# A change to a kernel

A Trainium2 kernel in Tile for eight cores. Each change is traced through the code before it is run; then its result is given, and at the end why.

## The inputs

From the reference program:

~~~python
kernel_name = 'mk_adaln_attn_ffn_d1_seqx_r4_66250a'
~~~

The reference program's inputs, by name, type and shape, before any split over the cores:

~~~text
x: bfloat16 [32, 256, 256]
cond_8: bfloat16 [32, 8]
L0_cond_W_base: bfloat16 [256, 256]
L0_cond_b_base: bfloat16 [256]
L0_cond_As: bfloat16 [8, 16, 256]
L0_cond_Bs: bfloat16 [8, 256, 16]
L0_attn_Wq: bfloat16 [256, 256]
L0_attn_Wk: bfloat16 [256, 256]
L0_attn_Wv: bfloat16 [256, 256]
L0_attn_Wb: bfloat16 [16, 256]
L0_attn_Wo: bfloat16 [256, 256]
L0_attn_conv_q: bfloat16 [256, 4]
L0_attn_conv_k: bfloat16 [256, 4]
L0_attn_conv_v: bfloat16 [256, 4]
L0_attn_o_norm_w: bfloat16 [16]
L0_cond2_weight: bfloat16 [8, 256, 256]
L0_cond2_mask: bfloat16 [256, 256]
L0_cond2_bias: bfloat16 [256]
L0_ffn_W_fc: bfloat16 [1024, 256]
L0_ffn_W_proj: bfloat16 [256, 1024]
~~~

## The kernel

This version passes the check below. Parts that the changes do not touch are left out, as marked.

~~~python
import numpy as np
import concourse.bass as bass
import concourse.tile as tile
from concourse import mybir
from concourse.replica_groups import PhysicalAddress, get_dma_mask_from_physical, logical_to_physical_core_id
F32 = mybir.dt.float32
BF = mybir.dt.bfloat16
ACT = mybir.ActivationFunctionType
ALU = mybir.AluOpType
AX = mybir.AxisListType
def input_shard_spec():
    ax = ("core_a", "core_b", "hbm")
# ... lines 13 to 15 left out
    for _ in range(5):
# ... lines 17 to 23 left out
        for _ in range(80):
# ... lines 25 to 31 left out
def _sign_bias(th):
    t = np.float32(th)
    up = t if t > th else np.nextafter(t, np.float32(np.inf))
    return -float(np.float32(2.0) * up - np.spacing(t))
def _const_table():
    p = np.arange(128)
    ident = np.eye(128)
    ones = (p[:, None] // 16 == p[None, :] // 16).astype(np.float64)
    ist = (p[:, None] % 16 == np.arange(16)[None, :]).astype(np.float64)
    tri = (np.arange(16)[None, :] >= p[:, None] % 16).astype(np.float64)
    eye16 = np.broadcast_to(np.eye(16).reshape(1, 256), (128, 256))
    sel = (np.arange(128)[None, :] // 16 == p[:, None]).astype(np.float64)
    sel16 = (np.arange(256)[None, :] // 16 == p[:, None]).astype(np.float64)
    ind = np.concatenate([(p[:, None] // 16 + 8 * j == np.arange(16)[None, :]) for j in range(2)], axis=1).astype(np.float64)
# ... lines 46 to 52 stand in the diff
    dst = PhysicalAddress.from_phys(dst_phys, node_id=arm.node_id_4)
    return dst.pnc, dst.rid, get_dma_mask_from_physical(src.phys, dst_phys)
def _route_from(arm, base, r):
    a = logical_to_physical_core_id(base % 128 + r, arm.node_id_4, trn_type="TRN2")
    b = logical_to_physical_core_id(base % 128, arm.node_id_4, trn_type="TRN2")
    return get_dma_mask_from_physical(a, b)
def kernel(tc, ins, outs):
    nc = tc.nc
    NG, NB = 2, 2
    NN = 2 * NB
    out = outs[0]
    V, S, P, T, D = nc.vector, nc.scalar, nc.gpsimd, nc.tensor, nc.sync
    table = nc.inline_tensor(_const_table(), name="consts_tbl")
    from contextlib import ExitStack
    with ExitStack() as es:
        cp = es.enter_context(tc.sbuf_pool(name="cp", bufs=1))
# ... lines 69 to 74 stand in the diff
        P.dma_start(cst[:], table[:, :])
        ident, ones16 = cst[:, 0:128], cst[:, 128:256]
        ist, tri = cst[:, 256:272], cst[:, 272:288]
        sel8, rep16 = cst[0:8, 544:672], cst[0:16, 672:800]
        sel16 = cst[0:16, 800:1056]
        ind = cst[:, 1056:1088].rearrange("p (a h) -> p a h", a=2)
        ident5, identh = cst[:, 1088:1216], cst[:, 1216:1344]
        eye16 = cst[:, 288:544].rearrange("p (j t) -> p j t", j=16)
        xn = cp.tile([128, 8, 256], BF, name="xn")
        xsrc = ins["x"][:, :, :].rearrange("b (l p) c -> p (b l) c", p=128)
        D.dma_start(xn[:, 0:4, :], xsrc[:, 0:4, :])
        early0 = cp.tile([128, 8192], BF, name="early0", tag="exB1")
# ... lines 87 to 93 left out
        def ld_rows(key, eng, rows, which=0):
# ... lines 95 to 99 left out
        as_n = carve(0, 256)
        S.dma_start(as_n, ins["L0_cond_As"][:, :, :].flatten_outer_dims())
        wb_n = ld_rows("L0_cond_W_base", S, 256)
        bs_n = carve(0, 256).rearrange("p (n e r) -> p n e r", n=2, e=8)
        for ot in range(2):
# ... lines 105 to 108 left out
        bias2 = cp.tile([128, 2], BF, name="bias2")
        onw = cp.tile([16, 1], BF, name="onw")
        wbeta_n = cp.tile([16, 256], BF, name="wbeta_n")
        cv = cp.tile([128, 3, 2, 4], BF, name="cv")
        with nc.allow_non_contiguous_dma("small parameter loads"):
# ... lines 114 to 116 left out
            wk_n = ld_rows("L0_attn_Wk", D, 256)
            D.dma_start(wbeta_n[:], ins["L0_attn_Wb"][:, :])
            for j, kk in ((2, "v"), (0, "q")):
                D.dma_start(cv[:, j], ins["L0_attn_conv_" + kk][:, :].rearrange("(n p) k -> p n k", p=128))
            D.dma_start(xn[:, 4:8, :], xsrc[:, 4:8, :])
            wv_n = ld_rows("L0_attn_Wv", D, 256)
            wq_n = ld_rows("L0_attn_Wq", D, 256)
        wo_n = ld_rows("L0_attn_Wo", D, 256)
        mask_n = ld_rows("L0_cond2_mask", D, 256)
        w2_n = carve(1, 4096).rearrange("p (g n c) -> p g n c", g=8, n=2)
        for g in range(8):
            D.dma_start(w2_n[:, g], ins["L0_cond2_weight"][g, :, :].rearrange("(n p) c -> p n c", p=128))
        wfc_n = ld_rows("L0_ffn_W_fc", D, 1024)
        wpj_n = ld_rows("L0_ffn_W_proj", D, 256)
        def zeroed(tag):
# ... lines 132 to 138 stand in the diff
            P.dma_start(onw[:], ins["L0_attn_o_norm_w"][:].unsqueeze(1))
        kqis = []
        for gi in range(NG):
# ... lines 142 to 153 stand in the diff
        for k in range(5):
            V.memset(thb[:, k:k + 1], _sign_bias(lif[k]))
        pc_ = bank("pc_")
# ... lines 157 to 162 stand in the diff
                pt = ps.tile([128, 8, 128], BF, name="tp", tag="mm")
                for j, a in enumerate(bl):
                    T.transpose(pt[:, j, :], a, ident)
                if act and scale is None:
                    S.copy(dst_view(i0, i0 + len(bl)), pt[:, 0:len(bl), :])
                elif scale is None:
                    V.tensor_copy(dst_view(i0, i0 + len(bl)), pt[:, 0:len(bl), :])
                else:
                    V.tensor_scalar(dst_view(i0, i0 + len(bl)), pt[:, 0:len(bl), :], scale, None, op0=ALU.mult)
        xT = cp.tile([128, 2, 4, 256], BF, name="xT")
        def do_xT(gi):
            for ct in range(2):
                pt = ps.tile([128, 4, 128], BF, name="tp", tag="mm")
                for j in range(4):
                    T.transpose(pt[:, j, :], xn[:, gi * 4 + j, ct * 128:(ct + 1) * 128], ident)
                V.tensor_copy(xT[:, ct, gi * 2:gi * 2 + 2, :].rearrange("p b l -> p (b l)"), pt[:].rearrange("p a b -> p (a b)"))
        def wT(name, nat, nrow, ncol, scale=None, act=False):
            t = cp.tile([128, ncol // 128, nrow], BF, name=name)
            R, C = nrow // 128, ncol // 128
# ... lines 182 to 198 stand in the diff
                    T.matmul(pb[:], nat[:, ot, ct * 128:(ct + 1) * 128], dg[:, ot].rearrange("p k o -> p (k o)"), start=True, stop=True)
                    if ct:
# ... lines 201 to 246 stand in the diff
            b0 = gi * NB
            pm = bank()
            for ct in range(2):
                T.matmul(pm[:], asT[:, ct, :], xT[:, ct, b0:b0 + NB, :].rearrange("p b l -> p (b l)"), start=(ct == 0), stop=(ct == 1))
# ... lines 251 to 256 stand in the diff
                ph = bank()
                for ct in range(2):
# ... lines 259 to 274 stand in the diff
                V.tensor_tensor(k2[:], ku[:, ht].rearrange("p b l -> p (b l)"), ku[:, ht].rearrange("p b l -> p (b l)"), op=ALU.mult)
                T.matmul(pk[0:16, :], ind[:, ht, :], k2[:], start=(ht == 0), stop=(ht == 1))
            yield
            ss = gp.tile([16, 512], F32, name="ss", tag="ln", bufs=2)
            V.tensor_scalar(ss[:], pk[0:16, :], 1e-12, None, op0=ALU.max)
# ... lines 280 to 298 stand in the diff
            for ct in range(2):
                for k in range(4):
                    T.matmul(pc[:], wtap[j][:, ct, k, ht * 128:(ht + 1) * 128], g["hT"][:, ct, :, k:k + 256], start=(n == 0), stop=(n == 7))
                    n += 1
            S.activation(dst, pc[:].rearrange("p (b l) -> p b l", b=NB), ACT.Silu)
        def stage_vv(gi):
            g = st[gi]
            vT = gp.tile([128, 2, NB, 256], BF, name="vT", tag=f"s3v{gi}" if False else f"s4{gi}")
            for ht in range(2):
                conv(g, 2, ht, vT[:, ht])
            P.tensor_tensor(vT[:].rearrange("p n b l -> p (n b l)"), vT[:].rearrange("p n b l -> p (n b l)"), g["rb"][:].rearrange("p n b l -> p (n b l)"), op=ALU.mult)
            g["vT"] = vT
        def stage_qq(gi):
            g = st[gi]
# ... lines 313 to 331 stand in the diff
                            src.rearrange("p (g x) -> p g x", x=16)[:, g0:g1].unsqueeze(2).to_broadcast([128, n, 8, 16]),
                            ones16.rearrange("p (h x) -> p h x", x=16).unsqueeze(1).to_broadcast([128, n, 8, 16]), op=ALU.mult)
        def kf(gi, a):
# ... lines 335 to 341 stand in the diff
            kall = g["kqi"][:].rearrange("p a n b l -> p a (n b l)")
            gc = gp.tile([128, 16, NN, 16], BF, name="gc", tag=f"s1{gi}")
            kc = gp.tile([128, 16, NN, 16], BF, name="kc", tag=f"s10{gi}")
            for i4 in range(4):
                pg = bank()
                for i in range(4):
                    for n in range(NN):
                        grp = n * 16 + i4 * 4 + i
                        o0 = (i * NN + n) * 32
                        T.matmul(pg[:, o0:o0 + 32], A[:, grp, :], kall[:, 0:2, grp * 16:grp * 16 + 16], start=True, stop=True)
                pf = pg[:].rearrange("p (g a t) -> p g a t", a=2, t=16)
                sl = slice(i4 * 4, i4 * 4 + 4)
                if gi == 0:
                    V.tensor_scalar(gc[:, sl].rearrange("p i n t -> p (i n) t"), pf[:, :, 0, :], -1.0, None, op0=ALU.mult)
# ... lines 356 to 362 stand in the diff
            for h in range(8):
                D.dma_start(gii[16 * h:16 * h + 16].rearrange("i s n t -> i s (n t)"), dg_[h].rearrange("s i x -> i s x"))
            g["gii"] = gii
        def stage_qk(gi):
            g = st[gi]
            A = exA[gi]
            qf = kf(gi, 2)
            qc = gp.tile([128, 16, NN, 16], BF, name="qc", tag=f"s5{gi}")
            for half in range(2):
                pg = bank()
# ... lines 373 to 388 stand in the diff
            vc = gp.tile([128, 16, NN, 16], BF, name="vc", tag=f"s10{gi}")
            for half in range(2):
                pv_ = bank()
                for q in range(32):
                    i, n = half * 8 + q // NN, q % NN
                    T.matmul(pv_[:, q * 16:q * 16 + 16], B[:, n * 16 + i, :], ist, start=True, stop=True)
                S.copy(vc[:, half * 8:half * 8 + 8].rearrange("p i n t -> p (i n t)"), pv_[:])
# ... lines 396 to 404 stand in the diff
                V.tensor_tensor(pv, an[:, t, :, 0:t].unsqueeze(1).to_broadcast([128, t, NN, t]), tt[:, 0:t, :, 0:t], op=ALU.mult)
# ... lines 406 to 419 stand in the diff
                sl = slice(16 * h, 16 * h + 16)
                D.dma_start(B[sl, :, sl], dt_[h].rearrange("s i (n t) -> s (i n) t", t=16))
            g["tcp"] = tcp
        def stage_w(gi):
            g = st[gi]
            B, C = exps[gi]
            tcp, vc = g["tcp"], g["vc"]
            wc = gp.tile([128, 16, NN, 16], BF, name="wc", tag=f"s1{gi}")
            for half in range(2):
                pw = bank()
                for q in range(32):
                    i, n = half * 8 + q // NN, q % NN
                    T.matmul(pw[:, q * 16:q * 16 + 16], C[:, i * NN + n, :], tcp[:, i, n, :], start=True, stop=True)
                if gi == 0:
# ... lines 434 to 440 stand in the diff
                pw = bank()
                for q in range(32):
                    i, n = half * 8 + q // NN, q % NN
                    T.matmul(pw[:, q * 16:q * 16 + 16], B[:, i * NN + n, :], vc[:, i, n, :], start=True, stop=True)
                if gi == 0:
                    S.copy(u0[:, half * 8:half * 8 + 8].rearrange("p i n t -> p (i n t)"), pw[:])
                else:
                    V.tensor_copy(u0[:, half * 8:half * 8 + 8].rearrange("p i n t -> p (i n t)"), pw[:])
            g["u0"] = u0
        def stage_scan(gi):
            g = st[gi]
            A = exA[gi]
            B, C = exps[gi]
            cut = CUT * NN
            u0 = g["u0"]
            uc = gp.tile([128, 16, NN, 16], BF, name="uc", tag=f"s7{gi}")
            sc = gp.tile([128, 16, NN, 16], BF, name="sc", tag=f"s8{gi}")
            P.memset(sc[:, 0], 0.0)
            g["uc"], g["sc"] = uc, sc
            pS = bank("pS")[:, 0:NN * 16]
            for i in range(16):
                if i:
                    pU = bank("pU")[:, 0:NN * 16]
                    uf = u0[:, i].rearrange("p n t -> p (n t)")
                    for n in range(NN):
                        T.matmul(pU[:, n * 16:n * 16 + 16], A[:, i * NN + n, :], sc[:, i, n, :], start=(gi != 0 or n == 0), stop=(gi != 0), skip_group_check=(gi == 0))
                    if gi == 0:
                        T.matmul(pU, ident, uf, start=False, stop=True, skip_group_check=True)
                        S.copy(uc[:, i].rearrange("p n t -> p (n t)"), pU)
                    else:
# ... lines 471 to 477 stand in the diff
                        T.matmul(pS[:, n * 16:n * 16 + 16], C[:, i * NN + n, :], ui[:, n, :], start=(i == 0 and n == 0), stop=(i == 14), skip_group_check=True)
                    if gi == 0:
                        S.copy(sc[:, i + 1].rearrange("p n t -> p (n t)"), pS)
                    else:
                        V.tensor_copy(sc[:, i + 1].rearrange("p n t -> p (n t)"), pS)
# ... lines 483 to 492 stand in the diff
            g = st[gi]
            A, E = exps[gi]
            kqi, qc, eps = g["kqi"], g["qc"], g["eps"]
            b0 = gi * NB
            onT = gp.tile([128, 2, 512], BF, name="onT", tag=f"s9{gi}")
            ocs = []
            pm = bank()
            for ht in range(2):
                po = bank()
                for b in range(NB):
                    n = ht * NB + b
                    for i in range(16):
                        o0 = b * 256 + i * 16
# ... lines 506 to 522 stand in the diff
                V.tensor_tensor(onT[:, ht, :], pb[:], ocs[ht][:], op=ALU.mult)
            yield
            x2T = gp.tile([128, 2, NB, 256], BF, name="x2T", tag=f"s11{gi}")
            woT = w["woT"]
            for ct in range(2):
                px = bank()
                for ht in range(2):
                    T.matmul(px[:], woT[:, ht, ct * 128:(ct + 1) * 128], onT[:, ht, :], start=(ht == 0), stop=False)
                T.matmul(px[:], ident, xT[:, ct, b0:b0 + NB, :].rearrange("p b l -> p (b l)"), start=False, stop=True)
                S.copy(x2T[:, ct].rearrange("p b l -> p (b l)"), px[:])
                yield
            h2 = gp.tile([128, 2, NB, 256], BF, name="h2", tag=f"s12{gi}")
            wbot = w["wbot"]
            for ot in range(2):
                ph = bank()
                for b in range(NB):
                    for tt in range(2):
# ... lines 540 to 546 stand in the diff
                for ct in range(2):
                    T.matmul(pf[:], w["wfcT"][:, ct, f * 128:(f + 1) * 128], h2[:, ct].rearrange("p b l -> p (b l)"), start=(ct == 0), stop=(ct == 1))
                r = gp.tile([128, 512], BF, name="r", tag="sq", bufs=2)
                S.activation(r[:], pf[:], ACT.Relu)
                V.tensor_tensor(hf(f), r[:], r[:], op=ALU.mult)
                yield
            ob = gp.tile([128, 4, 256], BF, name="ob", tag=f"s5{gi}")
            g["ob"] = ob
            for j2 in range(2):
                py = bank()
# ... lines 557 to 562 left out
                for jj in range(2):
                    j = j2 * 2 + jj
                    sl = slice(jj * 256, (jj + 1) * 256)
                    for ht in range(2):
                        T.matmul(pa[:, sl], onT[:, ht, j * 128:(j + 1) * 128], w["wo5"][:, ht, :], start=(jj == 0 and ht == 0), stop=False, skip_group_check=True)
                T.matmul(pa[:], ident5, xn[:, gi * 4 + j2 * 2:gi * 4 + j2 * 2 + 2, :].rearrange("p a c -> p (a c)"), start=False, stop=False, skip_group_check=True)
                for k in range(5):
                    mk = gp.tile([128, 512], BF, name="mk", tag="mk", bufs=3)
                    if k in (1, 3):
                        S.activation(mk[:], py[:], ACT.Sign, scale=2.0, bias=thb[:, k:k + 1])
                        T.matmul(pa[:], identh, mk[:], start=False, stop=False, skip_group_check=True)
                    else:
                        V.tensor_scalar(mk[:], py[:], lif[k], None, op0=ALU.is_gt)
                        T.matmul(pa[:], ident, mk[:], start=False, stop=(k == 4), skip_group_check=True)
# ... lines 577 to 583 stand in the diff
            a0, a1 = hf_ * 2, hf_ * 2 + 2
            sem = cc.sems[gi * 2 + hf_]
            D.dma_start(ov[:, 0, gi * 4 + a0:gi * 4 + a1, :], ob[:, a0:a1])
            for arm in tc.SwitchCoreId([mybir.EngineType.Pool], n=NARM):
                rank = arm.logical % 8
                base = arm.logical - rank
                if rank:
                    pid_, rid_, mask = _route(arm, base)
                    cc.remote_dma(land[:, rank - 1, a0:a1].rearrange("p a c -> p (a c)"), ob[:, a0:a1].rearrange("p a c -> p (a c)"),
                                  remote_sem=sem, pid=pid_, routing_id=rid_, dma_engine_mask=mask)
                else:
                    if gi == 0 and hf_ == 0:
                        cc.wait_entry_barrier(synchronizes=[t[:] for t in lands])
                    cc.wait_inc(sem, sum(bin(_route_from(arm, base, r)).count("1") for r in range(1, 8)), acquire=[land[:, :, a0:a1]])
                    for a in range(a0, a1):
                        P.dma_start(ov[:, 1:8, gi * 4 + a, :], land[:, :, a, :])
        def run(gen):
            for _ in gen:
                pass
        def weave(main, side, n):
# ... lines 604 to 648 stand in the diff
~~~

## The check

Each version is built for the chip and then run in the instruction-level simulator with its race detector on. The run must end, and the outputs must be finite and agree with the reference within bounds. A version can fail by a data race, a semaphore race, a deadlock, NaN or inf, wrong values, a read of memory that it has not written, or a refusal by the build. The simulator fills memory that was never written with NaN and refuses most reads of bytes that still belong to an earlier tile. Tile gives a tile its slot at its first write; tiles of one tag take their slots in the order in which the code first writes them, while other ready work may be reordered; a deadlock over slots is found when the kernel is built.

## Change 1, to the kernel above

~~~diff
--- before.py
+++ after.py
@@ -46,7 +46,7 @@
     rep = (np.arange(128)[None, :] % 16 == p[:, None]).astype(np.float64)
     return np.concatenate([ident, ones, ist, tri, eye16, sel, rep, sel16, ind, 5.0 * ident, 0.5 * ident], axis=1).astype(np.float32)
 NARM = 512
-CUT = 10
+CUT = 11
 def _route(arm, base):
     src = arm.pa
     dst_phys = logical_to_physical_core_id(base % 128, arm.node_id_4, trn_type="TRN2")
@@ -69,6 +69,9 @@
         gp = es.enter_context(tc.sbuf_pool(name="gp", bufs=1))
         ps = es.enter_context(tc.psum_pool(name="ps", bufs=8))
         dp = es.enter_context(tc.tile_pool(name="dp", bufs=2, space=bass.MemorySpace.DRAM if hasattr(bass, "MemorySpace") else bass.MemoryType.DRAM))
+        ENG = mybir.EngineType
+        order = ExitStack()
+        order.enter_context(tc.manual_schedule(engines={ENG.PE, ENG.Activation, ENG.DVE, ENG.SP, ENG.Pool}))
         def bank(name="mm", dt=F32, w=512):
             return ps.tile([128, w], dt, name=name, tag="mm")
         cst = cp.tile([128, 1344], BF, name="cst")
@@ -132,7 +135,6 @@
             t = cp.tile([128, 64, 128], BF, name="ex" + tag, tag="ex" + tag)
             P.memset(t[:].rearrange("p a b -> p (a b)").bitcast(F32), 0.0)
             return t
-        exA0 = zeroed("A0")
         with nc.allow_non_contiguous_dma("small parameter loads"):
             P.dma_start(y_bc[:], ins["cond_8"][:, :].flatten().unsqueeze(0).to_broadcast([128, 32]))
             P.dma_start(bias2[:], ins["L0_cond2_bias"][:].rearrange("(n p) -> p n", p=128))
@@ -142,12 +144,13 @@
             t = gp.tile([128, 3, 2, NB, 256], BF, name="kqi", tag=f"kqi{gi}")
             P.tensor_copy(t[:, 1].rearrange("p n b (i s) -> p (n b i) s", s=16), ist.unsqueeze(1).to_broadcast([128, 64, 16]))
             kqis.append(t)
-        exA = [exA0, zeroed("A1")]
-        exps = [[zeroed("B0"), zeroed("C0")], None]
-        small = cp.tile([128, 16], F32, name="small")
+        exA = [cp.tile([128, 64, 128], BF, name=f"exA{gi}", tag=f"exA{gi}") for gi in range(NG)]
+        exps = [[zeroed("B0"), zeroed("C0")], [None, None]]
+        small = cp.tile([128, 24], F32, name="small")
         cond2x, bb32, b232, onw32 = small[:, 0:4], small[:, 4:6], small[:, 6:8], small[:, 8:9]
         half_, p2 = small[:, 9:10], small[:, 10:11]
         thb = small[:, 11:16]
+        bmask = small[:, 16:24]
         V.memset(half_, 0.50000006)
         V.memset(p2, 0.2)
         lif = _lif_thresholds()
@@ -157,6 +160,7 @@
         T.matmul(pc_[:, 0:4], sel8, cond_n[:], start=True, stop=True)
         V.tensor_scalar(cond2x, pc_[:, 0:4], 2.0, None, op0=ALU.mult)
         V.tensor_copy(bb32, bbase[:])
+        V.tensor_copy(bmask, ones16[:, ::16])
         def transposes(dst_view, blocks, scale=None, act=False):
             for i0 in range(0, len(blocks), 8):
                 bl = blocks[i0:i0 + 8]
@@ -182,17 +186,16 @@
             flat = t[:].rearrange("p c (r q) -> p (c r) q", q=128)
             transposes(lambda a, b: flat[:, a:b, :], [nat[:, r, c * 128:(c + 1) * 128] for c in range(C) for r in range(R)], scale, act)
             return t
-        do_xT(0)
-        asT = wT("asT", as_n.unsqueeze(1), 128, 256)
-        wbT = wT("wbT", wb_n, 256, 256)
-        bsT = wT("bsT", bs_n.rearrange("p n e r -> p n (e r)"), 256, 128)
         wtap = {}
-        def make_tap(j, nat):
+        def make_dg(j):
             dg = gp.tile([128, 2, 4, 128], BF, name=f"dg{j}", tag=("s120", "s121", "s80")[j])
             V.tensor_tensor(dg[:].rearrange("p a k o -> p (a k) o"),
                             cv[:, j].rearrange("p a k -> p (a k)").unsqueeze(2).to_broadcast([128, 8, 128]),
                             ident.unsqueeze(1).to_broadcast([128, 8, 128]), op=ALU.mult)
+            return dg
+        def make_tap(j, nat, dg):
             t = cp.tile([128, 2, 4, 256], BF, name=f"wtap{j}", tag=f"wtap{j}")
+            wtap[j] = t
             for ot in range(2):
                 for ct in range(2):
                     pb = bank()
@@ -201,46 +204,54 @@
                         S.copy(t[:, ct, :, ot * 128:(ot + 1) * 128], pb[:].rearrange("p (k o) -> p k o", k=4))
                     else:
                         V.tensor_copy(t[:, ct, :, ot * 128:(ot + 1) * 128], pb[:].rearrange("p (k o) -> p k o", k=4))
-            wtap[j] = t
-        make_tap(1, wk_n)
+        dg1 = make_dg(1)
         wbetaT = cp.tile([128, 2, 16], BF, name="wbetaT")
-        pt = ps.tile([128, 2, 16], BF, name="tp", tag="mm")
-        for ct in range(2):
-            T.transpose(pt[:, ct, :], wbeta_n[:, ct * 128:(ct + 1) * 128], cst[0:16, 0:16])
-        V.tensor_copy(wbetaT[:], pt[:])
+        def make_beta():
+            pt = ps.tile([128, 2, 16], BF, name="tp", tag="mm")
+            for ct in range(2):
+                T.transpose(pt[:, ct, :], wbeta_n[:, ct * 128:(ct + 1) * 128], cst[0:16, 0:16])
+            V.tensor_copy(wbetaT[:], pt[:])
+        do_xT(0)
+        asT = wT("asT", as_n.unsqueeze(1), 128, 256)
+        wbT = wT("wbT", wb_n, 256, 256)
+        bsT = wT("bsT", bs_n.rearrange("p n e r -> p n (e r)"), 256, 128)
         w = {}
-        def late_weights():
-            V.tensor_copy(b232, bias2[:])
-            po_ = bank("po_")
-            T.matmul(po_[:, 0:1], rep16, onw[:], start=True, stop=True)
-            V.tensor_copy(onw32, po_[:, 0:1])
+        def late_dy():
             dy = carve(1, 4096).rearrange("p (g b o) -> p g b o", g=8, b=4)
             yv = y_bc[:].rearrange("p (b g) -> p b g", g=8)
             for g in range(8):
                 P.tensor_tensor(dy[:, g], yv[:, :, g].unsqueeze(2).to_broadcast([128, 4, 128]),
                                 ident.unsqueeze(1).to_broadcast([128, 4, 128]), op=ALU.mult)
+            w["dy"] = dy
+        def late_small():
+            V.tensor_copy(b232, bias2[:])
+            po_ = bank("po_")
+            T.matmul(po_[:, 0:1], rep16, onw[:], start=True, stop=True)
+            V.tensor_copy(onw32, po_[:, 0:1])
+        def late_wo():
             w["maskT"] = wT("maskT", mask_n, 256, 256, act=True)
-            yield
-            w["wfcT"] = wT("wfcT", wfc_n, 1024, 256, act=True)
-            yield
-            w["wpjT"] = wT("wpjT", wpj_n, 256, 1024, act=True)
-            yield
+            t = cp.tile([128, 2, 256], BF, name="woT")
+            pt = ps.tile([128, 4, 128], BF, name="tp", tag="mm")
+            for c in range(2):
+                for r in range(2):
+                    T.transpose(pt[:, c * 2 + r, :], wo_n[:, r, c * 128:(c + 1) * 128], ident)
+            S.activation(t[:].rearrange("p c q -> p (c q)"), pt[:].rearrange("p a q -> p (a q)"), ACT.Copy, scale=onw32)
+            w["woT"] = t
+            wo5 = cp.tile([128, 2, 256], BF, name="wo5")
+            P.tensor_scalar(wo5[:], t[:], 5.0, None, op0=ALU.mult)
+            w["wo5"] = wo5
+        def late_wbot():
             wbot = cp.tile([128, 2, 4, 256], BF, name="wbot")
             w["wbot"] = wbot
             for tt in range(2):
                 for ot in range(2):
                     pb = bank()
                     for g in range(8):
-                        T.matmul(pb[:], w2_n[:, g, ot, tt * 128:(tt + 1) * 128], dy[:, g].rearrange("p b o -> p (b o)"), start=(g == 0), stop=(g == 7))
+                        T.matmul(pb[:], w2_n[:, g, ot, tt * 128:(tt + 1) * 128], w["dy"][:, g].rearrange("p b o -> p (b o)"), start=(g == 0), stop=(g == 7))
                     wr = gp.tile([128, 512], F32, name="wr", tag="ln", bufs=2)
                     S.copy(wr[:], pb[:])
                     P.tensor_tensor(wbot[:, tt, :, ot * 128:(ot + 1) * 128], wr[:].rearrange("p (b o) -> p b o", b=4),
                                     w["maskT"][:, tt, ot * 128:(ot + 1) * 128].unsqueeze(1).to_broadcast([128, 4, 128]), op=ALU.mult)
-                    yield
-            w["woT"] = wT("woT", wo_n, 256, 256, scale=onw32)
-            wo5 = cp.tile([128, 2, 256], BF, name="wo5")
-            P.tensor_scalar(wo5[:], w["woT"][:], 5.0, None, op0=ALU.mult)
-            w["wo5"] = wo5
         st = [dict() for _ in range(NG)]
         def stage_qkv(gi):
             g = st[gi]
@@ -251,6 +262,7 @@
             ms = gp.tile([128, NB, 256], BF, name="ms", tag=f"s11{gi}")
             for b in range(NB):
                 S.activation(ms[:, b, :], pm[:, b * 256:(b + 1) * 256], ACT.Copy, scale=cond2x[:, b0 + b:b0 + b + 1])
+            yield
             hT = gp.tile([128, 2, NB, 259], BF, name="hT", tag=f"s3{gi}")
             V.memset(hT[:, :, :, 0:3], 0.0)
             for ot in range(2):
@@ -259,16 +271,18 @@
                     T.matmul(ph[:], wbT[:, ct, ot * 128:(ot + 1) * 128], xT[:, ct, b0:b0 + NB, :].rearrange("p b l -> p (b l)"), start=(ct == 0), stop=False)
                 T.matmul(ph[:], bsT[:, 0, ot * 128:(ot + 1) * 128], ms[:].rearrange("p b l -> p (b l)"), start=False, stop=True)
                 V.tensor_scalar(hT[:, ot, :, 3:259], ph[:].rearrange("p (b l) -> p b l", b=NB), bb32[:, ot:ot + 1], None, op0=ALU.add)
+            yield
             pbt = bank()
             for ct in range(2):
                 T.matmul(pbt[0:16, :], wbetaT[:, ct, :], hT[:, ct, :, 3:259], start=(ct == 0), stop=(ct == 1))
-            th = gp.tile([16, 512], F32, name="th", tag="ln", bufs=2)
+            th = gp.tile([16, 512], F32, name="th", tag=f"th{gi}", bufs=1)
             S.activation(th[:], pbt[0:16, :], ACT.Tanh, scale=0.5)
             kqi = kqis[gi]
             g["kqi"], g["hT"] = kqi, hT
             ku = gp.tile([128, 2, NB, 256], BF, name="ku", tag=f"s1{gi}")
             for ht in range(2):
                 conv(g, 1, ht, ku[:, ht])
+            yield
             pk = bank()
             for ht in range(2):
                 k2 = gp.tile([128, 512], BF, name="k2", tag="sq", bufs=2)
@@ -280,19 +294,22 @@
             S.activation(th[:], th[:], ACT.Ln, scale=0.5, bias=half_[0:16, :])
             S.activation(ss[:], ss[:], ACT.Ln)
             V.tensor_tensor(ss[:], ss[:], th[:], op=ALU.subtract)
-            sb = gp.tile([16, 2, 512], BF, name="sb", tag="sb", bufs=1)
+            sb = gp.tile([16, 2, 512], BF, name="sb", tag="sb", bufs=2)
             S.activation(sb[:, 1, :], ss[:], ACT.Exp, scale=-0.5)
             S.activation(sb[:, 0, :], th[:], ACT.Exp, scale=0.5)
+            yield
             rb = gp.tile([128, 2, NB, 256], BF, name="rb", tag=f"s5{gi}")
             for ht in range(2):
                 pb = bank()
                 T.matmul(pb[:], sel16[:, ht * 128:(ht + 1) * 128], sb[:, 1, :], start=True, stop=True)
                 V.tensor_tensor(kqi[:, 0, ht].rearrange("p b l -> p (b l)"), pb[:], ku[:, ht].rearrange("p b l -> p (b l)"), op=ALU.mult)
+            yield
             for ht in range(2):
                 pb = bank()
                 T.matmul(pb[:], sel16[:, ht * 128:(ht + 1) * 128], sb[:, 0, :], start=True, stop=True)
                 S.copy(rb[:, ht].rearrange("p b l -> p (b l)"), pb[:])
             g["rb"] = rb
+            yield
         def conv(g, j, ht, dst):
             pc = bank()
             n = 0
@@ -313,19 +330,24 @@
             kqi = g["kqi"]
             for ht in range(2):
                 conv(g, 0, ht, kqi[:, 2, ht])
+            yield
             eps = gp.tile([16, 512], F32, name="eps", tag=f"s6{gi}")
             pq = bank()
             for ht in range(2):
                 q2 = gp.tile([128, 512], BF, name="q2", tag="sq", bufs=2)
                 P.tensor_tensor(q2[:], kqi[:, 2, ht].rearrange("p b l -> p (b l)"), kqi[:, 2, ht].rearrange("p b l -> p (b l)"), op=ALU.mult)
                 T.matmul(pq[0:16, :], ind[:, ht, :], q2[:], start=(ht == 0), stop=(ht == 1))
+            yield
             V.tensor_scalar(eps[:], pq[0:16, :], 16e-6 * 16.0, 1.6e-17 * 16.0, op0=ALU.mult, op1=ALU.max)
             g["eps"] = eps
-        def expand(dst, src, g0=0, g1=64):
+        def expand(dst, src, g0=0, g1=64, eng=D):
             sv = src.rearrange("p (g x) -> p g x", x=16)
             for h in range(8):
                 sl = slice(16 * h, 16 * h + 16)
-                D.dma_start(dst[sl, g0:g1, sl], sv[sl, g0:g1])
+                eng.dma_start(dst[sl, g0:g1, sl], sv[sl, g0:g1])
+        def expand_m(dst, src):
+            for h in range(8):
+                V.tensor_scalar(dst[:, :, 16 * h:16 * h + 16], src.rearrange("p (g x) -> p g x", x=16), bmask[:, h:h + 1], None, op0=ALU.mult)
         def expand_v(dst, src, g0, g1):
             n = g1 - g0
             V.tensor_tensor(dst[:, g0:g1, :].rearrange("p g (h x) -> p g h x", x=16),
@@ -335,7 +357,7 @@
             return st[gi]["kqi"][:, a].rearrange("p n b l -> p (n b l)")
         def stage_e1(gi):
             g = st[gi]
-            expand(exA[gi], kf(gi, 0))
+            expand_m(exA[gi], kf(gi, 0))
         def stage_g(gi):
             g = st[gi]
             A = exA[gi]
@@ -356,7 +378,10 @@
                 else:
                     S.mul(gc[:, sl].rearrange("p i n t -> p (i n) t"), pf[:, :, 0, :], -1.0)
                 S.copy(kc[:, sl].rearrange("p i n t -> p (i n) t"), pf[:, :, 1, :])
-            g["kc"] = kc
+            g["kc"], g["gc"] = kc, gc
+        def stage_gd(gi):
+            g = st[gi]
+            gc = g["gc"]
             gii = gp.tile([128, 16, NN, 16], BF, name="gii", tag=f"s7{gi}")
             dg_ = dp.tile([8, 16, 16, 64], BF, name="dg_", tag="dg_")
             D.dma_start(dg_[:].rearrange("h s i x -> (h s) (i x)"), gc[:].rearrange("p i n t -> p (i n t)"))
@@ -373,16 +398,15 @@
                 for q in range(32):
                     grp = (q % NN) * 16 + half * 8 + q // NN
                     T.matmul(pg[:, q * 16:q * 16 + 16], A[:, grp, :], qf[:, grp * 16:grp * 16 + 16], start=True, stop=True)
+                yield
                 V.tensor_tensor(qc[:, half * 8:half * 8 + 8].rearrange("p i n t -> p (i n) t"), pg[:].rearrange("p (g t) -> p g t", t=16), tri.unsqueeze(1).to_broadcast([128, 32, 16]), op=ALU.mult)
             g["qc"] = qc
         def stage_e2(gi):
             g = st[gi]
-            if exps[gi] is None:
-                exps[gi] = [zeroed("B1"), zeroed("C1")]
             B, C = exps[gi]
             expand(B, g["vT"][:].rearrange("p n b l -> p (n b l)"))
         def stage_e3(gi):
-            expand(exps[gi][1], st[gi]["kc"][:].rearrange("p i n t -> p (i n t)"))
+            expand(exps[gi][1], st[gi]["kc"][:].rearrange("p i n t -> p (i n t)"), eng=(S if gi == 0 else D))
         def stage_v(gi):
             g = st[gi]
             B, C = exps[gi]
@@ -396,9 +420,7 @@
             g["vc"] = vc
         def stage_sub_a(gi):
             g = st[gi]
-            an = g["gii"]
-            tt = gp.tile([128, 16, NN, 16], BF, name="tt", tag=f"s9{gi}")
-            P.tensor_copy(tt[:], eye16.unsqueeze(2).to_broadcast([128, 16, NN, 16]))
+            an, tt = g["gii"], g["tt"]
             for t in range(1, 16):
                 pr = gp.tile([128, 15 * NN * 15], BF, name="pr", tag="pr")
                 pv = pr[:, 0:t * NN * t].rearrange("p (j n s) -> p j n s", j=t, n=NN)
@@ -406,14 +428,17 @@
                 with nc.allow_low_precision("bf16 inverse entries"):
                     V.tensor_reduce(tt[:, 0:t, :, t], pv, axis=AX.X, op=ALU.add)
                 yield
-            g["tt"] = tt
+        def stage_tt(gi):
+            tt = gp.tile([128, 16, NN, 16], BF, name="tt", tag=f"s9{gi}")
+            P.tensor_copy(tt[:], eye16.unsqueeze(2).to_broadcast([128, 16, NN, 16]))
+            st[gi]["tt"] = tt
         def stage_sub_b(gi):
             g = st[gi]
             tt = g["tt"]
             tcp = gp.tile([128, 16, NN, 16], BF, name="tcp", tag=f"s4{gi}")
             dt_ = dp.tile([8, 16, 16, 64], BF, name="dt_", tag="dt_")
             for h in range(8):
-                D.dma_start(dt_[h].rearrange("s i x -> i s x"), tt[16 * h:16 * h + 16].rearrange("i s n t -> i s (n t)"))
+                (S if (gi == 0 and h % 2) else D).dma_start(dt_[h].rearrange("s i x -> i s x"), tt[16 * h:16 * h + 16].rearrange("i s n t -> i s (n t)"))
             D.dma_start(tcp[:].rearrange("p i n t -> p (i n t)"), dt_[:].rearrange("h s i x -> (h s) (i x)"))
             B = exps[gi][0]
             for h in range(8):
@@ -434,7 +459,10 @@
                     S.mul(wc[:, half * 8:half * 8 + 8].rearrange("p i n t -> p (i n t)"), pw[:], -1.0)
                 else:
                     V.tensor_scalar(wc[:, half * 8:half * 8 + 8].rearrange("p i n t -> p (i n t)"), pw[:], -1.0, None, op0=ALU.mult)
-            expand(exA[gi], wc[:].rearrange("p i n t -> p (i n t)"))
+            if gi == 0:
+                expand(exA[gi], wc[:].rearrange("p i n t -> p (i n t)"))
+            else:
+                expand_m(exA[gi], wc[:].rearrange("p i n t -> p (i n t)"))
             yield
             u0 = gp.tile([128, 16, NN, 16], BF, name="u0", tag=f"s12{gi}")
             for half in range(2):
@@ -471,7 +499,7 @@
                         V.tensor_tensor(uc[:, i].rearrange("p n t -> p (n t)"), pU, uf, op=ALU.add)
                     ui = uc[:, i]
                 else:
-                    P.tensor_copy(uc[:, 0], u0[:, 0])
+                    (S.copy if gi == 0 else V.tensor_copy)(uc[:, 0], u0[:, 0])
                     ui = u0[:, 0]
                 if i < 15:
                     for n in range(NN):
@@ -483,10 +511,14 @@
                 yield
                 if i == CUT - 1:
                     expand(B, sc[:].rearrange("p i n t -> p (i n t)"), 0, cut)
-                    expand(C, uc[:].rearrange("p i n t -> p (i n t)"), 0, cut)
+                    expand(C, uc[:].rearrange("p i n t -> p (i n t)"), 0, cut, eng=P)
         def stage_tail(gi):
             g = st[gi]
             B, C = exps[gi]
+            if gi == 0:
+                expand(B, g["sc"][:].rearrange("p i n t -> p (i n t)"), CUT * NN, 64)
+                expand(C, g["uc"][:].rearrange("p i n t -> p (i n t)"), CUT * NN, 64, eng=P)
+                return
             expand_v(B, g["sc"][:].rearrange("p i n t -> p (i n t)"), CUT * NN, 64)
             expand_v(C, g["uc"][:].rearrange("p i n t -> p (i n t)"), CUT * NN, 64)
         def stage_out(gi, w):
@@ -506,17 +538,23 @@
                         T.matmul(po[:, o0:o0 + 16], E[:, i * NN + n, :], qc[:, i, n, :], start=True, stop=(i == 0))
                         if i:
                             T.matmul(po[:, o0:o0 + 16], A[:, i * NN + n, :], kqi[:, 2, ht, b, i * 16:i * 16 + 16], start=False, stop=True)
-                oc = gp.tile([128, 512], BF, name="oc", tag="oc", bufs=2)
-                V.tensor_copy(oc[:], po[:])
+                    yield
+                oc = gp.tile([128, 512], BF, name="oc", tag=f"oc{gi}", bufs=2)
+                if gi == 0:
+                    S.copy(oc[:], po[:])
+                else:
+                    V.tensor_copy(oc[:], po[:])
                 o2 = gp.tile([128, 512], BF, name="o2", tag="sq", bufs=2)
                 S.activation(o2[:], po[:], ACT.Square)
                 T.matmul(pm[0:16, :], ind[:, ht, :], o2[:], start=(ht == 0), stop=(ht == 1))
                 ocs.append(oc)
+            yield
             ss = gp.tile([16, 512], F32, name="ss", tag="ln", bufs=2)
             V.tensor_tensor(ss[:], pm[0:16, :], eps[:], op=ALU.add)
             S.activation(ss[:], ss[:], ACT.Ln, scale=1.0 / 16.0)
-            sb = gp.tile([16, 2, 512], BF, name="sb", tag="sb", bufs=1)
+            sb = gp.tile([16, 2, 512], BF, name="sb", tag="sb", bufs=2)
             S.activation(sb[:, 0, :], ss[:], ACT.Exp, scale=-0.5)
+            yield
             for ht in range(2):
                 pb = bank()
                 T.matmul(pb[:], sel16[:, ht * 128:(ht + 1) * 128], sb[:, 0, :], start=True, stop=True)
@@ -540,7 +578,7 @@
                         T.matmul(ph[:, b * 256:(b + 1) * 256], wbot[:, tt, b0 + b, ot * 128:(ot + 1) * 128], x2T[:, tt, b, :], start=(tt == 0), stop=(tt == 1))
                 S.activation(h2[:, ot].rearrange("p b l -> p (b l)"), ph[:], ACT.Identity, bias=b232[:, ot:ot + 1])
                 yield
-            hfa = [cp.tile([128, 4, 512], BF, name="hf", tag=f"wtap{q}") for q in range(2)]
+            hfa = [cp.tile([128, 4, 512], BF, name="hf", tag=(f"wtap{q}" if gi == 0 else ("exB0", "exC0")[q])) for q in range(2)]
             hf = lambda f: hfa[f // 4][:, f % 4, :]
             for f in range(8):
                 pf = bank()
@@ -577,7 +615,6 @@
                 S.activation(ob[:, j2 * 2:j2 * 2 + 2, :].rearrange("p a c -> p (a c)"), pa[:], ACT.Identity, scale=0.2, bias=p2)
                 g["half"] = j2
                 yield
-            g["ob"] = ob
         ov = out[:, :, :].rearrange("(r b) (l p) c -> p r (b l) c", r=8, p=128)
         def send(cc, gi, hf_):
             ob, land = st[gi]["ob"], lands[gi]
@@ -604,45 +641,109 @@
             for _ in main:
                 for _ in range(n):
                     next(side, None)
+        def zip_(a, b):
+            live = [a, b]
+            while live:
+                for x in list(live):
+                    if next(x, live) is live:
+                        live.remove(x)
         q0, q1 = stage_qkv(0), stage_qkv(1)
         next(q0)
+        make_tap(1, wk_n, dg1)
+        next(q0)
+        make_beta()
         do_xT(1)
-        run(q0)
+        next(q1)
+        next(q0)
+        next(q1)
+        dg2 = make_dg(2)
+        dg0 = make_dg(0)
+        make_tap(2, wv_n, dg2)
+        next(q0)
+        next(q1)
+        next(q0)
+        late_dy()
+        next(q0)
         stage_e1(0)
+        make_tap(0, wq_n, dg0)
         next(q1)
-        make_tap(2, wv_n)
-        run(q1)
         stage_g(0)
+        stage_gd(0)
+        next(q1)
+        w["wfcT"] = wT("wfcT", wfc_n, 1024, 256)
+        next(q0)
+        next(q1)
         stage_e1(1)
+        late_small()
+        w["wpjT"] = wT("wpjT", wpj_n, 256, 1024, act=True)
+        stage_tt(0)
         stage_vv(0)
+        next(q1)
         stage_e2(0)
+        late_wo()
+        exps[1][0] = zeroed("B1")
+        stage_g(1)
+        stage_gd(1)
         stage_e3(0)
-        stage_g(1)
-        run(stage_sub_a(0))
+        stage_tt(1)
+        sub0, sub1 = stage_sub_a(0), stage_sub_a(1)
         stage_vv(1)
-        make_tap(0, wq_n)
+        late_wbot()
+        exps[1][1] = zeroed("C1")
         stage_v(0)
+        qq0, qq1 = stage_qq(0), stage_qq(1)
+        next(qq0)
+        next(qq0)
+        run(sub0)
         stage_sub_b(0)
-        stage_qq(0)
-        stage_qk(0)
-        run(late_weights())
+        qk0, qk1 = stage_qk(0), stage_qk(1)
+        next(qk0)
+        w0 = stage_w(0)
+        run(sub1)
+        run(qq0)
+        run(qk0)
+        next(w0)
+        run(w0)
         stage_e2(1)
         stage_e3(1)
-        stage_v(1)
-        run(stage_sub_a(1))
-        stage_qq(1)
-        stage_qk(1)
-        run(stage_w(0))
-        run(stage_scan(0))
         stage_sub_b(1)
-        run(stage_w(1))
-        run(stage_scan(1))
+        next(qq1)
+        sc0, sc1 = stage_scan(0), stage_scan(1)
+        for i in range(16):
+            next(sc0)
+            if i == 2:
+                run(qq1)
+            if i == 4:
+                run(qk1)
+            if i == 6:
+                stage_v(1)
+            if i == 9:
+                w1 = stage_w(1)
+                next(w1)
+            if i == 11:
+                run(w1)
+            if i >= 12:
+                next(sc1)
+        run(sc0)
         stage_tail(0)
+        out0 = stage_out(0, w)
+        for i in range(4, 16):
+            next(sc1)
+            if i >= 10:
+                next(out0)
+        run(sc1)
         stage_tail(1)
+        order.close()
         lands = [cp.tile([128, 7, 4, 256], BF, name="land", tag=f"exA{gi}") for gi in range(NG)]
         with tc.collective(replica_groups=[list(range(8))], shared_outs=[t[:] for t in lands], sems=2 * NG) as cc:
-            for gi in range(NG):
-                o = stage_out(gi, w)
-                for _ in o:
-                    if "half" in st[gi]:
-                        send(cc, gi, st[gi].pop("half"))
+            with tc.manual_schedule(engines={ENG.PE, ENG.Activation, ENG.DVE}):
+                gens = [out0, stage_out(1, w)]
+                done = [False, False]
+                while not all(done):
+                    for gi in range(NG):
+                        if done[gi]:
+                            continue
+                        if next(gens[gi], gens) is gens:
+                            done[gi] = True
+                        if "half" in st[gi]:
+                            send(cc, gi, st[gi].pop("half"))
~~~

### Trace

1. The diff in order.
- `CUT` goes from 10 to 11.
- A `manual_schedule` on all five engines opens; `order.close()` ends it before the collective.
- `zeroed("A0")` and `zeroed("A1")` become plain `exA` tiles. `exps[1]` becomes `[None, None]`. `small` widens to 24 columns and gains `bmask`.
- `make_tap` splits into `make_dg` and `make_tap`. `late_weights` splits into `late_dy`, `late_small`, `late_wo`, `late_wbot`.
- `stage_qkv`, `stage_qq`, `stage_qk`, `stage_out` gain yields. `th` gets tag `th{gi}`, `sb` gets two buffers, `oc` becomes per group.
- `expand` gains `eng`, `expand_m` is new, and `stage_e1` and `stage_w(1)` use it.
- `stage_gd` and `stage_tt` are split out. Some copies and DMAs move engine. `stage_tail(0)` uses DMAs.
- `hf` of group 1 takes tags `exB0` and `exC0`.
- The driver at the bottom is rewritten as a hand interleaving.

2. Does an unzeroed `exA` get read unwritten? `expand_m` writes `dst[:, :, 16*h:16*h+16]` for h = 0..7, columns 0 to 127 of all 64 groups on all 128 partitions. `bmask` is `ones16[:, ::16]`, so column h is 1 where p//16 == h. The result is a full block-diagonal tile, zeros included. `stage_e1(0)` precedes `stage_g(0)`, and `stage_e1(1)` precedes `stage_g(1)`. The later DMA `expand` of `wc` in group 0 touches only diagonal blocks, so the zeros remain. This closes.

3. Natural weights share slots with `exB1`/`exC1`. `early0` carries tag `exB1`. The body of `carve` is left out, but the call `carve(1, 4096)` for `w2_n` and `dy` separates the second area. Before `zeroed("B1")` the driver has run all three taps, `wfcT`, `wpjT` and `late_wo`, which reads `mask_n` and `wo_n`. Before `zeroed("C1")` it has run `late_wbot`, the last reader of `w2_n` and `dy`. Both memsets therefore stand after the last readers in program order.

4. Could fixed program order deadlock over a slot? Count the yields of `stage_qkv`: ms, hT, ku, pk, sb, kqi, rb, seven in all.
- `s10`: `ku0` is last read in `next(q0)` number 6; `gc0` comes later in `stage_g(0)`; `wc0` comes after `stage_gd(0)`.
- `s11`: `ku1` is last read in q1 number 6, ahead of `stage_g(1)`.
- `s100`: `kc0` is read by `stage_e3(0)`, then `vc0` is written in `stage_v(0)`.
- `s50`: `rb0` is read in `stage_vv(0)`, then `qc0` is written in `next(qk0)`.
- `s80`, `s120`, `s121`: `dg2`, `dg0`, `dg1` are consumed by their taps long before `sc0`, `u0` and `u1`.
- `s70`, `s71`: `gii` is finished by `run(sub0)` and `run(sub1)` before `uc`.
- `sb`: sb0 and sb1 overlap, with two buffers.
No earlier first write waits on a later reader.

5. PSUM has eight slots. Banks held across yields are `pk` or `pq`, a `pg` in `stage_qk`, `pS` of each scan, and `pm`, `po` and `py` of `stage_out`. In the second loop, `pS1`, `pm0`, `po0` plus one `pU` and temporaries stay below eight. This closes.

6. Scan with CUT = 11: `cut` = 44. The expansions run on the resume after i = 10. Step i reads `C` groups 4i to 4i+3, so groups 0 to 43 are finished by i = 10, and later steps read from 44 on. `uc[10]` and `sc[10]` are written by then. `stage_tail(0)` follows `run(sc0)` and writes 44 to 63. `sc1` gets four steps at i = 12..15 and twelve more, total 16. `out0` gets six steps, four for the po halves, one after pm, one after sb, so no `half` is lost.

7. Group 0, order of uses of `B0`. `stage_e2(0)` puts v into B. `stage_v(0)` reads it with `B[:, n * 16 + i, :]` against `ist`. Only then `stage_sub_b(0)` runs `D.dma_start(B[sl, :, sl], dt_[h]...)`, replacing v with the inverse entries, which `stage_w` reads for `u0`. The order is right.

8. Group 1, the same question: is v read out of `B1` before it is replaced? The driver runs `stage_e2(1)`, `stage_e3(1)`, `stage_sub_b(1)`. The diff removes `stage_v(1)` from between `stage_e3(1)` and `stage_sub_b(1)`. The new call stands in the scan loop under `if i == 6: stage_v(1)`, which comes after.
`stage_sub_b(1)` writes `B[sl, :, sl]` for h = 0..7, covering every group and every diagonal block. All v values in `B1` are therefore gone. Tile orders the DMAs as write after write, so no race arises. `vT1` cannot supply v either: `stage_v` reads only `B, C = exps[gi]`, and `tcp` has taken tag `s41`.

9. Following it: at i = 6 `stage_v(1)` multiplies the inverse blocks with `ist`, so `vc1` holds entries of the transposed inverse, in the wrong group order as well, instead of v. At i = 11, `stage_w(1)` forms `u0` from `B1` and `vc1`. `u0` drives the whole scan of group 1, then `onT`, the attention residual and the FFN of batches 2 and 3. All bytes are written and the inverse entries are finite, so nothing points to NaN; `stage_out` normalises, with `eps` keeping the Ln argument positive.

10. Remaining places. `late_wo` uses `ACT.Copy` with a `[128,1]` scale, which the Trainium skill on ScalarE allows as a per-partition pointer operand, and `onw32` is written by `late_small` earlier. `hf` of group 1 takes `exB0`/`exC0` after `out0` has passed its po reads. SBUF grows by about 8 KiB per partition (th, sb, oc); the total cannot be formed from the printed lines.

11. Weighing: the misplaced `stage_v(1)` is certain on every schedule, since program order itself sets the wrong dependence. Slots, banks and unwritten reads closed; the space total is the only open rival. The forecast is finite but wrong output for the second group's batches.

Verdict before the run: it gives wrong values (chance of passing: 4 in 100).

### Result

The version was refused by the build.

~~~text
ValueError: Not enough space for pool "gp" with 78.84375 kb per partition, max_allocated=0 in MemoryType.SB. There was 71.3125 kb per partition left
Pool allocated at kernel.py:89
~~~

## Trying a fix

Pool `gp` asks for 78.84375 KiB per partition, and 71.3125 are left to it: 7.53125 too much. The change adds 8 KiB to `gp`: tags `th0` and `th1` 2 KiB each, where `th` formerly shared `ln`; a second 2 KiB buffer of `sb`; and two more 1 KiB buffers of `oc`. The repair here frees that without joining the interleaved groups. `th` fits the equal slot `s6{gi}`, whose `eps` is first written after the last read of `th`. The two `oc` tiles of a group fit `s4{gi}` and `s10{gi}`, whose `tcp` and `vc` end in `stage_w`. `sb` keeps both buffers, because `sb1` is written before `sb0` is last read. Step 8's fault is mended too: `stage_v(1)` goes ahead of `stage_sub_b(1)`.

~~~diff
--- before.py
+++ after.py
@@ -276,5 +276,5 @@
             for ct in range(2):
                 T.matmul(pbt[0:16, :], wbetaT[:, ct, :], hT[:, ct, :, 3:259], start=(ct == 0), stop=(ct == 1))
-            th = gp.tile([16, 512], F32, name="th", tag=f"th{gi}", bufs=1)
+            th = gp.tile([16, 512], F32, name="th", tag=f"s6{gi}")
             S.activation(th[:], pbt[0:16, :], ACT.Tanh, scale=0.5)
             kqi = kqis[gi]
@@ -540,5 +540,5 @@
                             T.matmul(po[:, o0:o0 + 16], A[:, i * NN + n, :], kqi[:, 2, ht, b, i * 16:i * 16 + 16], start=False, stop=True)
                     yield
-                oc = gp.tile([128, 512], BF, name="oc", tag=f"oc{gi}", bufs=2)
+                oc = gp.tile([128, 512], BF, name="oc", tag=(f"s4{gi}", f"s10{gi}")[ht])
                 if gi == 0:
                     S.copy(oc[:], po[:])
@@ -707,4 +707,5 @@
         stage_e2(1)
         stage_e3(1)
+        stage_v(1)
         stage_sub_b(1)
         next(qq1)
@@ -716,6 +717,4 @@
             if i == 4:
                 run(qk1)
-            if i == 6:
-                stage_v(1)
             if i == 9:
                 w1 = stage_w(1)
~~~

The patch takes 4 KiB of `th` and 4 KiB of `oc` out of `gp`, so the request falls to 70.84375 KiB, under 71.3125. Every new slot holder is first written after the last printed reader of the earlier one. `vc1` now takes v before the inverse replaces it. The remaining risk is what the size refusal hid: a slot or engine-order deadlock in the fixed schedule, or a clash in the collective section, which rests partly on left-out lines. Chance of passing: 66 in 100.

The patched version passed the check.

The run confirms that `gp` now fits and that the check finds no deadlock or other fault in the patched version; the patched version was not run on a chip. The patch cures the shortage: eight KiB of tiles share slots with dead or not yet written ones, and `sb` keeps both buffers. It gives up the place of `stage_v(1)` inside the scan of group 0. That move was not run alone, so the wrong values are not proven by a run.

## Why change 1 failed

The rule that decides the case comes from the message: a pool that wants more bytes per partition than are left to it is refused. In that request each tag counts with all its buffers, at the size of its largest tile. Before the change, `gp` wanted 70.84375 KiB of 71.34375, so half a KiB was spare. The change adds 8 KiB to `gp`, and the wider `small` in `cp` takes 0.03125 KiB from what is left.

The second fault has its own rule, traced in step 8: v must be read out of `B1` before the inverse is written over it.

On a chip. The build refuses this version, so no program exists and nothing reaches a chip.

The trace in hindsight. Step 10 went wrong: "the total cannot be formed from the printed lines". It counted the 8 KiB growth correctly and stopped.

The printed `gp` tiles do give the refused figure:
- `kqi{gi}`: 12 KiB
- eleven `s…` tags for two groups: 44, plus 0.0625 because `hT` has 259 columns
- `ln`, `sb`, the two `th` tags and the two `oc` tags: 4 each
- `mk` 3, `sq` 2, and `pr` 1.78125 after padding

The printed `cp` tiles sum to about 136.4 KiB: six `ex` tags of 16, three `wtap` tags of 4, `xn`, `xT`, `wfcT`, `wpjT` and `wbot` at 4 each, `cst` at 2.625, and small ones. Together that is about 215.25 KiB, above the roughly 208 KiB usable that the Trainium skill's SBUF page gives, before any left-out tile. Step 11 then ranked value errors above a refusal, although the build comes first.

Steps 8 and 9 trace `stage_v(1)` after `stage_sub_b(1)` correctly in the code, but the wrong values were not run. The patched version calls `stage_v(1)` before `stage_sub_b(1)`, so it lacks that order.

Step 4 has a small slip that changes nothing: `next(qk0)` stops at the new `yield` ahead of the `V.tensor_tensor(qc...)`, so `qc0` is first written in `run(qk0)`, which still comes after `stage_vv(0)`.

To carry over. When a change adds a tag, splits a shared one, raises `bufs` or enlarges a tile, add up all printed tags of both SBUF pools in bytes against the usable size, however small the growth is. Do it before weighing any fault that needs a built program.
